# A change to a kernel

A Trainium2 kernel in Tile. Each change is traced through the code before it is run; then its result is given, and at the end why.

## The inputs

From the reference program:

~~~python
kernel_name = 'mk_gnn_resnorm_d1_gnn_r8_658456'
_drawn_inputs = setup_inputs
def setup_inputs(seed: int=0):
    np.random.seed(seed)
    _w = jnp.asarray
    def _rec_inputs():
        import jax
        import jax.numpy as jnp
        _gk = jax.random.key(seed)
        x = -0.0005121 + 1.001 * jax.random.normal(jax.random.fold_in(_gk, 1), (12500, 64), jnp.float32)
        src = jax.random.randint(jax.random.fold_in(_gk, 2), (400000,), 0, 12500, jnp.int32)
        dst = jnp.minimum((12500 * jax.random.uniform(jax.random.fold_in(_gk, 3), (400000,)) ** 2.0).astype(jnp.int32), 99999)
        _o = jnp.argsort(dst, stable=True)
        src = src[_o]
        dst = dst[_o]
        edge_attr_64 = -9.77346e-05 + 0.999888 * jax.random.normal(jax.random.fold_in(_gk, 12), (400000, 64), jnp.float32)
        return (x, src, dst, edge_attr_64)
    x, src, dst, edge_attr_64 = _rec_inputs()
    def _L0_gnn_setup():
        import jax, jax.numpy as jnp
        import numpy as np
        N_NODES = 6250
        N_EDGES = 100000
        NDIM_IN = 64
        EDIM = 64
        NDIM_OUT = 64
        key = jax.random.key(seed)
        ks = jax.random.split(key, 8)
        def xav(k, shape):
            fan_in, fan_out = (shape[0], shape[-1])
            std = np.sqrt(2.0) * np.sqrt(2.0 / (fan_in + fan_out))
            return jax.random.normal(k, shape, dtype=jnp.float32) * std
        return {'nfeats': jax.random.normal(ks[0], (N_NODES, NDIM_IN), dtype=jnp.float32), 'efeats': jax.random.normal(ks[1], (N_EDGES, EDIM), dtype=jnp.float32), 'W_ne': xav(ks[2], (NDIM_IN + EDIM, NDIM_OUT)), 'W_attn': xav(ks[3], (2 * NDIM_IN + EDIM, 1)), 'b_attn': jnp.zeros((1,), dtype=jnp.float32), 'W_out': xav(ks[4], (NDIM_IN + NDIM_OUT, NDIM_OUT)), 'src': jax.random.randint(ks[5], (N_EDGES,), 0, N_NODES, dtype=jnp.int64 if jax.config.jax_enable_x64 else jnp.int32), 'dst': jax.random.randint(ks[6], (N_EDGES,), 0, N_NODES, dtype=jnp.int64 if jax.config.jax_enable_x64 else jnp.int32)}
    _L0_gnn_all = _L0_gnn_setup()
    _L0_gnn_in = {k: v for k, v in _L0_gnn_all.items() if k in ('W_ne', 'W_attn', 'b_attn', 'W_out')}
    del _L0_gnn_all
    return {'x': x, 'src': src, 'dst': dst, 'edge_attr_64': edge_attr_64, 'L0_gnn_W_ne': _L0_gnn_in['W_ne'], 'L0_gnn_W_attn': _L0_gnn_in['W_attn'], 'L0_gnn_b_attn': _L0_gnn_in['b_attn'], 'L0_gnn_W_out': _L0_gnn_in['W_out']}
def setup_inputs(seed=0):
    import zlib
    import numpy as np
    out = dict(_drawn_inputs(seed))
    spreads = {}
    factors = {}
    for name, (base, spread) in spreads.items():
        noise = np.random.default_rng([zlib.crc32(name.encode()), seed]).standard_normal(out[name].shape)
        drawn = base * np.exp(spread * noise) if base else spread * noise
        out[name] = jnp.asarray(drawn.astype(out[name].dtype))
    for name, factor in factors.items():
        out[name] = (out[name] * factor).astype(out[name].dtype)
    return out
~~~

## The kernel

This version passes the check below. Parts that the changes do not touch are left out, as marked.

~~~python
from contextlib import ExitStack, nullcontext
import concourse.bass as bass
import concourse.tile as tile
from concourse import mybir
from concourse.bass import ds
from concourse.masks import make_identity
from concourse._compat import with_exitstack
F32 = mybir.dt.float32
I32 = mybir.dt.int32
AF = mybir.ActivationFunctionType
OP = mybir.AluOpType
AX = mybir.AxisListType
P = 128
T = 4
# ... lines 15 to 22 left out
BG = 32
BIG = 6
LOWS = 6
SG = 4
BS = 16
HQ = 4
EW = 65
ZB = 8
# ... lines 31 to 41 left out
NBC = 4
# ... lines 43 to 47 left out
def sorted_path(ctx, tc, x, dst, idx, edge, w_ne, w_attn, b_attn, w_out, out, flag):
    nc = tc.nc
    N, D = x.shape
    E = edge.shape[0]
    NB = (N + P - 1) // P
    NFULL = N // P
    TAIL = N - NFULL * P
# ... lines 55 to 58 left out
    within = "a destination is a node"
# ... lines 60 to 73 left out
    while left > 0:
# ... lines 75 to 82 left out
    chunk_sizes = [n for n, many in CHUNKS for _ in range(many)]
    chunk_ends = {sum(chunk_sizes[:c + 1]): n for c, n in enumerate(chunk_sizes)}
    assert HC * ND == P and HC * D <= 512 and sum(chunk_sizes) == DG == NODS[-1][0] and all(a in chunk_ends for a in begins[1:])
    def nodes_of(g):
        return next(n for upto, n in NODS if g < upto)
# ... lines 88 to 92 left out
    edges_ = sorted({*begins, *(upto for upto, _ in NODS)})
# ... lines 94 to 155 left out
    held = const.tile([1, 4], F32, name="held")
# ... lines 157 to 159 left out
    feats = loop.enter_context(tc.tile_pool(name="feats", bufs=ZB))
    tiny = loop.enter_context(tc.tile_pool(name="tiny", bufs=2))
    psum = loop.enter_context(tc.tile_pool(name="psum", bufs=2, space=bass.MemoryType.PSUM))
    def cut(bank, *widths):
        at, out_ = 0, []
# ... lines 165 to 170 left out
    slots, w_edge, alpha, win, ysum, scrap = cut(fixed, S, D, T * BG, SG * S, SG * T, 8)
# ... lines 172 to 174 left out
    win = win.rearrange("p (g s) -> p g s", g=SG)
    ysum = ysum.rearrange("p (g t) -> p g t", g=SG)
# ... lines 177 to 194 left out
        at = slice(a, b)
# ... lines 196 to 210 left out
    def listed(k):
# ... lines 212 to 217 left out
        for a in range(0, G - last, SG if k == 0 else G):
            b = min(a + (SG if k == 0 else G), G - last)
# ... lines 220 to 235 left out
    def edges(g0, n):
        ze = feats.tile([P, SG, T, D], F32, name="ze", bufs=3)
# ... lines 238 to 245 left out
    def gather(g0, n, srcs, b0, plain):
        zx = feats.tile([P, SG, T, EW + D], F32, name="zx")
# ... lines 248 to 257 left out
    def ahead_of(g0, n, b0):
        Sk = widths[starts.index(b0)]
        ze = early.pop(g0) if g0 in early else edges(g0, n)
        wrow = tiny.tile([P, SG, S], F32, name="wrow")[:, :, 0:Sk]
# ... lines 262 to 270 left out
    def scores(g0, n, zx, drel, b0, plain):
# ... lines 272 to 277 left out
        pr = feats.tile([P, SG, T, D], F32, name="pr", bufs=1)
        nc.vector.tensor_tensor(pr[0:r, 0:n], ze[0:r, 0:n],
                                w_edge[0:r].unsqueeze(1).to_broadcast([r, n, T, D]), op=OP.mult)
        nc.vector.tensor_reduce(ysum[0:r, 0:n], pr[0:r, 0:n], axis=AX.X, op=OP.add)
        if plain:
            nc.vector.tensor_tensor(pr[:, 0:n], zx[:, 0:n, :, 1:EW],
                                    w_src.unsqueeze(1).unsqueeze(1).to_broadcast([P, n, T, D]), op=OP.mult)
            nc.vector.tensor_reduce(zx[:, 0:n, :, 0], pr[:, 0:n], axis=AX.X, op=OP.add)
        nc.vector.tensor_tensor(ysum[0:r, 0:n], ysum[0:r, 0:n], zx[0:r, 0:n, :, 0], op=OP.add)
        hot = work.tile([P, SG, T, S], BF16, name="hot", bufs=HB)[:, :, :, 0:Sk]
# ... lines 288 to 291 left out
        at = pr[:, :, :, 0:Sk]
        nc.vector.tensor_tensor(at[0:r, 0:n], hot[0:r, 0:n],
                                win[0:r, 0:n, 0:Sk].unsqueeze(2).to_broadcast([r, n, T, Sk]), op=OP.mult)
        sdst = tiny.tile([P, SG, T], F32, name="sdst")
# ... lines 296 to 300 left out
        of = edge[g0 * GE:(g0 + n) * GE, :]
# ... lines 302 to 327 left out
    def spare():
        return psum.tile([P, SG, P], F32, name="pg", bufs=4).rearrange("p a b -> p (a b)")
# ... lines 330 to 334 left out
    def look_rows(g0, n, loads):
# ... lines 336 to 338 left out
        pr = feats.tile([P, SG, T, D], F32, name="pr", bufs=1)
        total = tiny.tile([P, 2, EACH, T], F32, name="total")[:, :, 0:n]
        nc.vector.tensor_tensor(pr[:, 0:n], ed[:, 0:n], w_edge.unsqueeze(1).to_broadcast([P, n, T, D]), op=OP.mult)
        nc.vector.tensor_reduce(total[:, 0], pr[:, 0:n], axis=AX.X, op=OP.add)
        at = pr[:, SG - 1].rearrange("p t f -> p (t f)")[:, 0:n * T * many].rearrange("p (g t n) -> p g t n", g=n, n=many)
# ... lines 344 to 350 left out
    def look_scores(g, found):
        pr = feats.tile([P, SG, T, D], F32, name="pr", bufs=1)
        hits = pr.rearrange("p g t f -> p (g t f)")[:, 0:T * NB].rearrange("p (t h) -> p t h", t=T)
# ... lines 354 to 360 left out
    def dense_counts(g):
# ... lines 362 to 371 left out
        to = psum.tile([P, SG, P], F32, name="pg", bufs=4).rearrange("p a b -> p (a b)")[:, 0:wide]
# ... lines 373 to 375 left out
    def dense_sum(g, to):
        _, vs = nc.values_load_multi_w_load_instructions(
            rel[0:1, g:g + 1], engines=(EngineType.DVE,), min_val=0, max_val=ND - nodes_of(g),
            skip_runtime_bounds_check_because=within)
        at = counts[:, :, ds(vs[0], nodes_of(g))]
# ... lines 381 to 391 left out
    def node_of(g):
        _, vs = nc.values_load_multi_w_load_instructions(
# ... lines 394 to 410 left out
    def node_products(g0):
        pairs = psum.tile([P, SG, P], F32, name="pg", bufs=4).rearrange("p a b -> p (a b)")
# ... lines 413 to 417 left out
    def node_pick(g0, pairs):
        pr = feats.tile([P, SG, T, D], F32, name="pr", bufs=1)
        mine = pr[:, 0:2].rearrange("p g t f -> p (g t) f")
# ... lines 421 to 432 left out
        at = accd[0:D, ds(node_of(g0), ND)]
        nc.vector.tensor_tensor(at, at, z, op=OP.add)
# ... lines 435 to 441 left out
        line = tiny.tile([1, 2, P], F32, name="line", bufs=1)
# ... lines 443 to 446 left out
    def neighbours(k, d=None):
        g0, G = (starts[k], sizes[k]) if d is None else (begins[d], ROUNDS[d])
        d3 = d3s[k % 2] if d is None else d3d
# ... lines 450 to 465 left out
    def between(k, d=None):
        d3 = d3s[k % 2] if d is None else d3d
        k = k if d is None else NK + d
# ... lines 469 to 475 left out
        same = rows.tile([P, P + 1], F32, name="same", bufs=2)
        nc.scalar.activation(same, step, AF.Relu, bias=1.0)
# ... lines 478 to 491 left out
    def softmax(k, about, carry, d=None):
        G = sizes[k] if d is None else ROUNDS[d]
        first = carry is None
        meets = d == DB - 1
        R = HQ * G
        step, same, pen, mask = about[0:4]
# ... lines 498 to 501 left out
        if d is None and k and G < BS:
# ... lines 503 to 506 left out
        elif d is not None:
            nc.vector.memset(top[:, 0:1], FLOOR)
            nc.vector.memset(den[:, 0:1], 0.0)
        if d is not None:
# ... lines 511 to 524 left out
        yield
# ... lines 526 to 530 left out
        yield
# ... lines 532 to 553 left out
        yield
# ... lines 555 to 558 left out
        yield
# ... lines 560 to 568 left out
        if not first:
            both_ = scrap[0:1, 0:1]
            nc.vector.tensor_scalar(both_, rts[:, 0:1], den[:, 0:1], None, op0=OP.add)
            part = tiny.tile([1, 1], F32, name="part")
            nc.vector.reciprocal(part, both_)
            keep = tiny.tile([1, 1], F32, name="keep")
            nc.scalar.activation(keep, part, AF.Copy, scale=den[:, 0:1])
            to_col(ini[:, 2:3], keep.to_broadcast([1, P]))
            fac = ini[:, 2:3]
        if d is None and first:
# ... lines 579 to 590 left out
        if d is not None:
# ... lines 592 to 594 left out
    def weights(g0, n, hot, b0):
# ... lines 596 to 598 left out
        w = work.tile([P, SG, T, S], F32, name="w", bufs=4)[:, :, :, 0:Sk]
# ... lines 600 to 604 left out
    def bank(k):
        return psum.tile([P, SG, P], F32, name="pg", bufs=4)[:, :, 0:widths[k]]
    def products(k, pg, zx, w, groups, r=P):
# ... lines 608 to 616 left out
    def add_in(g0, n, pg, b0, fac):
        Sk = widths[starts.index(b0)]
        _, vs = nc.values_load_multi_w_load_instructions(
            d0i[0:1, g0:g0 + n], engines=(EngineType.DVE,), min_val=0, max_val=RING - 1,
            skip_runtime_bounds_check_because=within)
        for g in range(n):
            if g == 0 and fac is not None:
# ... lines 624 to 628 left out
    before = ExitStack()
# ... lines 630 to 637 left out
    for c0 in range(0, NB, CB):
        c1 = min(c0 + CB, NB)
        f1 = min(c1, NFULL)
        xt = xall[:, c0:c1, :]
        if c1 > NFULL:
            nc.vector.memset(xt[:, NFULL - c0:NB - c0, :], 0.0)
            nc.sync.dma_start(out=xt[0:TAIL, NFULL - c0, 1:EW], in_=x[NFULL * P:N, :])
# ... lines 645 to 663 left out
    with before:
# ... lines 665 to 681 left out
        with tc.manual_schedule(engines={EngineType.DVE, EngineType.Pool, EngineType.Activation, EngineType.PE, EngineType.SP}):
            lots0 = [(g0, SG) for g0 in range(DG, DG + sizes[0], SG)]
# ... lines 684 to 687 left out
            psd = psum.tile([P, SG, P], F32, name="pg", bufs=4)[0:NB, 0, :]
# ... lines 689 to 703 left out
            for g0 in range(0, NG, 3 * P):
                n = min(3 * P, NG - g0)
                pb = psum.tile([P, SG, P], F32, name="pg", bufs=4).rearrange("p k n -> p (k n)")
# ... lines 707 to 744 left out
            for c, (a, b) in enumerate(((starts[1], DG), (DG, begins[-2]))):
# ... lines 746 to 753 left out
    pwt = psum.tile([P, SG, P], F32, name="pg", bufs=4)
    nc.tensor.transpose(pwt[0:D, 0, :], wne, ident)
    for h in range(2):
        nc.scalar.dma_start(out=twice[h * D:(h + 1) * D, h * D:(h + 1) * D], in_=w_out[0:D, :])
    wt = work.tile([P, NBC // 2, P], F32, name="xtt", bufs=2)[0:D]
    nc.vector.tensor_copy(wt[:, 0, :], pwt[0:D, 0, :])
    nc.tensor.matmul(pwt[:, 1, 0:D], wt[:, 0, :], wout[:, 1, :], start=True, stop=True)
    nc.vector.tensor_copy(both, pwt[:, 1, 0:D])
    for g in range(2):
        nc.tensor.matmul(pwt[g * D:(g + 1) * D, 2, 0:D], wt[:, 0, D:P], wout[:, 1, :], start=True, stop=True)
    nc.vector.tensor_copy(edge_both, pwt[:, 2, 0:D])
    def late_of(k):
        nc.vector.tensor_scalar(lates[:, k:k + 1], d0b[:, starts[k] + sizes[k] - 1:starts[k] + sizes[k]],
                                float(S - RING - cleaned[-1] * P), None, op0=OP.add)
    def raised():
        worst = tiny.tile([P, 4], F32, name="worst")
        bad = tiny.tile([P, 4], F32, name="bad")
        for i, (col, op) in enumerate(((fars, OP.max), (ups, OP.max), (lates, OP.max), (earlies, OP.min))):
            nc.vector.tensor_reduce(worst[:, i:i + 1], col, axis=AX.X, op=op)
        nc.vector.tensor_scalar(bad[:, 0:3], worst[:, 0:3], 0.0, None, op0=OP.is_gt)
        nc.vector.tensor_scalar(bad[:, 3:4], worst[:, 3:4], 0.0, None, op0=OP.is_lt)
        pbad = psum.tile([P, SG, P], F32, name="pg", bufs=4)[0:1, 0, 0:4]
        nc.tensor.matmul(pbad, ones_col, bad, start=True, stop=True)
        some = tiny.tile([1, 1], F32, name="some")
        nc.vector.tensor_reduce(some, pbad, axis=AX.X, op=OP.max)
        nc.vector.tensor_scalar(some, some, 1.0, None, op0=OP.min)
        nc.vector.tensor_copy(flag, some)
    def size_of(c0):
        return {0: DBL, DBL: NBC - DBL}.get(c0, min(NBC, NB - c0))
    def sums_of(c0, j):
        a0 = c0 * P % RING + j * P
        return acc[:, a0:a0 + P] if c0 else accd[:, j * P:(j + 1) * P]
    def finish0(c0):
        pxt = psum.tile([P, NBC, P], F32, name="pg", bufs=4)
        for j in range(size_of(c0)):
            nc.tensor.transpose(pxt[0:D, j, :], xall[:, c0 + j, 1:EW], ident)
        return c0, pxt
    def finish1(c0, pxt):
        n = size_of(c0)
        assert n % 2 == 0
        xtt = work.tile([P, NBC // 2, P], F32, name="xtt", bufs=2)
        for h in range(2):
            nc.scalar.activation(xtt[h * D:(h + 1) * D, 0:n // 2, :],
                                 pxt[0:D, 0:n, :].rearrange("p (j h) q -> p h j q", h=2)[:, h], AF.Copy)
        return c0, xtt
    def x_part(c0, xtt, po, opens):
        for j in range(0, size_of(c0), 2):
            nc.tensor.matmul(po[:, j:j + 2, :], xtt[:, j // 2, :], twice, start=opens and j == 0, stop=False,
                             skip_group_check=True)
    def unwrap(c0):
        if c0 and c0 * P % RING == 0:
            nc.vector.tensor_tensor(acc[:, 0:S], acc[:, 0:S], acc[:, RING:RING + S], op=OP.add)
            if c0 * P + RING < N:
                nc.vector.memset(acc[:, RING:RING + S], 0.0)
    def front(c0, xtt, po, opens):
        x_part(c0, xtt, po, opens)
        return c0, po
    def behind_front(c0, po):
        unwrap(c0)
        for j in range(size_of(c0)):
            nc.tensor.matmul(po[:, j, :], sums_of(c0, j), both, start=False, stop=True,
                             skip_group_check=True)
        return c0, po
    def finish2(c0, xtt):
        n = size_of(c0)
        unwrap(c0)
        po = psum.tile([P, NBC, P], F32, name="pg", bufs=4)[:, 0:n, 0:D]
        x_part(c0, xtt, po, True)
        for j in range(n):
            nc.tensor.matmul(po[:, j, :], sums_of(c0, j), both, start=False, stop=bool(c0), skip_group_check=True)
            if not c0:
                nc.tensor.matmul(po[:, j, :], acce[:, j * P:(j + 1) * P], edge_both, start=False, stop=True,
                                 skip_group_check=True)
        if c0:
            cleaned.append(c0 + n)
        return c0, po
    def finish3(c0, po, more=True):
        n = size_of(c0)
        nf = min(n, NFULL - c0)
        a0 = c0 * P % RING
        if c0 == DBL:
            nc.vector.tensor_tensor(accd[:, 0:DN], accd[:, 0:DN], acc[:, 0:DN], op=OP.add)
# ... lines 836 to 852 stand in the diff
        if nf:
            nc.sync.dma_start(out=out[c0 * P:(c0 + nf) * P, :].rearrange("(b p) f -> p b f", p=P),
                              in_=yo[:, 0:nf, :])
        if n > nf:
            nc.scalar.dma_start(out=out[NFULL * P:N, :], in_=yo[0:TAIL, n - 1, :])
    cleaned = [0]
    due = [[] for _ in sizes]
    k = 0
    for c0 in (DBL, *range(NBC, NB, NBC)):
        share = min(1.0, (c0 + size_of(c0)) * P / N) ** 0.5
        need = E * share + LATE * (E * share * (1.0 - share)) ** 0.5 + GE / 4
        while k + 1 < len(sizes) and starts[k + 1] * GE < need:
            k += 1
        due[k].append(c0)
    with loop:
        carry = None
        done = []
        lots = [[(g0, min(SG, b0 + G - g0)) for g0 in range(b0, b0 + G, SG)] for b0, G in zip(starts, sizes)]
        for k, parts in enumerate(ENDS, len(sizes) - len(ENDS)):
            lots[k] = [(starts[k] + sum(parts[:i]), n) for i, n in enumerate(parts)]
        flat = [(g0, n, b0) for b0, lot in zip(starts, lots) for g0, n in lot]
        follows = {flat[i][0]: flat[i + 1] for i in range(len(flat) - 1)}
        sums = []
        def add_up(most=SG * BG):
            while sums and most:
                g0, n, pg, b0, fac = sums.pop(0)
                add_in(g0, n, pg, b0, fac)
                most -= 1
                k = starts.index(b0)
                if g0 + n == b0 + sizes[k]:
                    done.extend(due[k])
        later, behind = [], []
        def some_products():
            if later:
                k, g0, n, zx, w, b0, fac, g, pg = later[0]
                pg = bank(k) if pg is None else pg
                upto = min(n, g + SG // 2)
                products(k, pg, zx, w, range(g, upto))
                later[0][7:] = [upto, pg]
                if upto == n:
                    later.pop(0)
                    behind.append((g0, n, pg, b0, fac))
        looks, counting, open_counts = list(range(DG)), [], []
        seen, dense_carry, resolved_at, at_rest = [], None, None, []
        loads = rows_again = None
        def alike(todo):
            n = 0
            while n < min(EACH, len(todo)) and not (n and todo[n] in edges_) and not (n and todo[n] in chunk_ends):
                n += 1
            return [todo.pop(0) for _ in range(n)]
        def drawn(steps, between_):
            for n in range(4):
                next(steps)
                between_(n)
            try:
                next(steps)
                assert False
            except StopIteration as end:
                return end.value
        with tc.manual_schedule(engines={EngineType.PE, EngineType.DVE, EngineType.Activation, EngineType.SP}):
            ready, turns = {}, []
            resting, batch_looks, batch_counts = None, [], []
            for k in range(2):
                as_floats(k, lists[k])
                ready[k] = slots_of(k)
            about = between(0)
            at_ends(*about)
            nc.scalar.dma_start(out=wins[0], in_=wks[0])
            ahead_of(*flat[0])
            turned_x, ready_x, open_ = finish0(DBL), None, None
            block0 = edges_of = chunk_of = opened = fac_d = dense = summed = shared = None
            for k, G in enumerate(sizes):
                b0 = starts[k]
                final = k + 1 == len(sizes)
                srcs, drel = lists.pop(k), ready.pop(k)
                more = k + 2 < len(sizes)
                if more:
                    lists[k + 2] = listed(k + 2)
                if k + 1 < len(sizes):
                    neighbours(k + 1)
# ... lines 933 to 935 left out
                for i, (g0, n) in enumerate(lots[k]):
# ... lines 937 to 947 left out
                    if k == 0 and i == len(lots[k]) - 1:
                        for j in range(1, NW):
                            m = min(P, NG - j * P)
                            nc.sync.dma_start(out=wins[j][0:m, :], in_=wks[j][0:m])
                    if dense and i == 1:
                        next(dense[0])
                    hot = scores(g0, n, tiles[i], drel, b0, k == 0)
                    if i == 0:
                        if chunk_of is not None:
                            opened = node_products(chunk_of)
                        if edges_of or batch_looks or chunk_of is not None:
                            shared = spare()
                        if edges_of:
                            summed = edge_products(*edges_of, shared)
                    if dense and i == 0:
                        dense[1].append(lines_of(*dense[1])[4])
                        next(dense[0])
                    elif dense and i == 1:
                        next(dense[0])
                    elif dense and i == 2:
                        try:
                            next(dense[0])
                            assert False
                        except StopIteration as end:
                            fac_d, dense_carry = end.value
                        d = dense[2]
                        if fac_d is not None:
                            fac_c = tiny.tile([P, 1], F32, name="fac_c", bufs=1)
                            nc.scalar.activation(fac_c, fac_d, AF.Copy)
                            fac_d, fac_at = fac_c, (begins[d], k)
                        if d + 1 < DB:
                            for c in range(2):
                                nc.scalar.activation(held[:, c:c + 1], dense_carry[c], AF.Copy)
                            dense_carry = held[:, 0:1], held[:, 1:2]
                            neighbours(0, d + 1)
                        nc.scalar.activation(kept[:, :, kept_at(begins[d]):kept_at(begins[d]) + ROUNDS[d]], alpha[:, :, 0:ROUNDS[d]], AF.Copy)
                        counting.extend(range(begins[d], begins[d + 1]))
                        at_ends(*about)
                    elif dense and i == 3:
                        about = lines_of(*about)
                        after = between(k + 1)
                        dense = None
                    parts.append((g0, n, tiles[i], hot))
                    if k and i == 1 and (batch_looks or batch_counts or dense):
                        add_up()
                    if k and i < min(2, len(batch_looks)):
                        turns.append(look_turn(rows_ahead.pop(0)))
                        if i + 1 < len(batch_looks):
                            rows_ahead.append(look_row(batch_looks[i + 1]))
                    if k and i == 1 and batch_looks:
                        seen.append((batch_looks[0], look_products(turns.pop(0), shared)))
                    if k == 1 and i == 1:
                        nc.vector.memset(counts, 0.0)
                    if k and i == 2 and batch_looks:
                        look_rows(batch_looks[0], len(batch_looks), loads)
                    if k and i == 1 and batch_counts:
                        open_counts.append(dense_counts(batch_counts[0]))
                    if i == 3 and batch_counts:
                        rows_again = dense_edges(batch_counts[0], len(batch_counts), "ep", False)
                    if open_ and i == (0 if final or chunk_of is not None else 1):
                        finish3(*open_)
                        open_ = None
                    if i == 0:
                        if not dense:
                            about = lines_of(*about)
                        if turned_x:
                            ready_x, turned_x = finish1(*turned_x), None
                        if due[k] and not final:
                            nc.vector.tensor_scalar(earlies[:, k:k + 1], d0b[:, starts[k + 1]:starts[k + 1] + 1],
                                                    -float((due[k][-1] + size_of(due[k][-1])) * P), None, op0=OP.add)
                    if i == (0 if final else 1):
                        if more:
                            as_floats(k + 2, lists[k + 2])
                        if k + 1 < len(sizes) and not dense:
                            after = between(k + 1) if not k or resting is None else between(k, resting)
                    if resolved_at is not None and not looks and not counting and not batch_counts and k >= resolved_at + 1:
                        if i == 1 and block0 is None:
                            block0 = finish0(0)
                        elif i == 2 and block0:
                            block0 = finish2(*finish1(*block0))
# ... lines 1028 to 1033 stand in the diff
                        raised()
                        fronts = [front(*ready_x, pps[:, T * BS:T * BS + NBC * D].rearrange("p (j d) -> p j d", d=D), True)]
                        c0 = ready_x[0] + NBC
                        assert NB - NBC // 2 <= c0 < NB
                        x1 = finish1(*finish0(c0))
                        fronts.append(front(*x1, pps[:, T * BS + 2 * P + D:512].rearrange("p (j d) -> p j d", d=D), False))
                node_z = None
                def dense_step(n):
                    nonlocal opened, summed, resolved_at, node_z
                    if n == 0 and opened:
                        opened = node_pick(*opened)
                    if n == 0 and summed:
                        edge_sum(*summed)
                        summed = None
                    if seen:
                        look_scores(*seen.pop(0))
                    if n == 0:
                        while open_counts:
                            dense_sum(*open_counts.pop(0))
                    if n == 2 and behind:
                        sums.append(behind.pop(0))
                    add_up(1)
                    for _ in range(2 if n == 0 else 1):
                        some_products()
                    if n == 0 and opened:
                        node_z = node_turn(*opened, shared)
                    if n == 1 and node_z:
                        node_sum(*node_z)
                        if node_z[0] + chunk_sizes[-1] == DG:
                            resolved_at = k
                        opened = node_z = None
                    if n < 2 and n + 1 < len(batch_looks):
                        if n == 1:
                            turns.append(look_turn(rows_ahead.pop(0)))
                        seen.append((batch_looks[n + 1], look_products(turns.pop(0), spare())))
                    if n > 1 and n - 1 < len(batch_counts):
                        open_counts.append(dense_counts(batch_counts[n - 1]))
                fac, carry = drawn(softmax(k, about, carry), dense_step)
                if open_counts:
                    dense_sum(*open_counts.pop(0))
                if fac_d is not None and k > fac_at[1]:
                    at = node_of(fac_at[0])
                    for a1 in (accd[:, ds(at, 1)], acce[:, ds(at, 1)]):
                        nc.vector.tensor_scalar(a1, a1, fac_d, None, op0=OP.mult)
                    fac_d = None
                while later:
                    some_products()
                if final:
                    nc.scalar.activation(scrap_row[:, 0:1], ones_row[:, 0:1], AF.Sqrt)
                    lasts = [(g0, n, zx, weights(g0, n, hot, b0)) for g0, n, zx, hot in parts]
                assert not seen and (not final or not open_counts)
                sums.extend(behind)
                behind.clear()
                if final:
                    for i, (g0, n, zx, w) in enumerate(lasts):
                        pg = bank(k)
                        products(k, pg, zx, w, range(n), rows_of(g0, n))
                        sums.append((g0, n, pg, b0, fac if i == 0 else None))
                    break
                add_up()
                edges_of = chunk_of = None
                if batch_counts:
                    edges_of = (batch_counts[0], len(batch_counts), rows_again,
                                dense_weights(batch_counts[0], len(batch_counts)))
                    if batch_counts[-1] + 1 in chunk_ends:
                        chunk_of = batch_counts[-1] + 1 - chunk_ends[batch_counts[-1] + 1]
                if after and resting is None:
                    about = after
                    at_ends(*about)
                if done and ready_x:
                    assert done.pop(0) == ready_x[0]
                    open_, ready_x = finish2(*ready_x), None
                if not ready_x and cleaned[-1] < NB:
                    turned_x = finish0(cleaned[-1])
                late_of(k)
                if resting is not None:
                    assert not dense and (resting + 1 < DB or cleaned[-1] >= 2 * NBC)
                    for c in range(2):
                        nc.scalar.activation(held[:, 2 + c:3 + c], carry[c], AF.Copy)
                    carry = held[:, 2:3], held[:, 3:4]
                    at_ends(*after)
                for i, (g0, n, zx, hot) in enumerate(parts):
                    w = weights(g0, n, hot, b0)
                    if i == 1:
                        while open_counts:
                            dense_sum(*open_counts.pop(0))
                    if i < NOW:
                        pg = bank(k)
                        products(k, pg, zx, w, range(n))
                        sums.append((g0, n, pg, b0, fac if i == 0 else None))
                    else:
                        later.append([k, g0, n, zx, w, b0, None, 0, None])
                if resting is not None:
                    dense_about = list(after)
                    dense = softmax(k, dense_about, dense_carry, resting), dense_about, resting
                    next(dense[0])
                    about = between(k + 1)
                if more:
                    ready[k + 2] = slots_of(k + 2)
            add_up()
# ... lines 1134 to 1141 stand in the diff
    E = edge.shape[0]
    NB = (N + P - 1) // P
    NFULL = N // P
    TAIL = N - NFULL * P
    NG = idx.shape[0]
    NSLOT = U + LOOK
    RW = D + 2
    AW = D + RW
    const = ctx.enter_context(tc.tile_pool(name="const", bufs=1))
    dram = ctx.enter_context(tc.tile_pool(name="dram", bufs=1, space=bass.MemoryType.DRAM))
    ident = const.tile([P, P], F32, name="ident")
    make_identity(nc, ident)
    attn = const.tile([P, 3 * D], F32, name="attn")
    nc.sync.dma_start(out=attn, in_=w_attn.rearrange("k o -> o k").to_broadcast([P, 3 * D]))
    b_col = const.tile([P, 1], F32, name="b_col")
    nc.sync.dma_start(out=b_col, in_=b_attn.unsqueeze(0).to_broadcast([P, 1]))
    wne = const.tile([P, D], F32, name="wne")
    nc.scalar.dma_start(out=wne[0:D, :], in_=w_ne[D:2 * D, :])
    nc.scalar.dma_start(out=wne[D:2 * D, :], in_=w_ne[0:D, :])
    wout = const.tile([D, 2, D], F32, name="wout")
    nc.scalar.dma_start(out=wout, in_=w_out.rearrange("(h k) o -> k h o", h=2))
    w_edge = attn[:, 2 * D:3 * D].unsqueeze(1)
    part = const.tile([P, 1], F32, name="part")
    nc.gpsimd.iota(part, pattern=[[0, 1]], base=0, channel_multiplier=1,
                   allow_small_or_imprecise_dtypes=True)
    blkbase = const.tile([P, NB + 1], F32, name="blkbase")
    nc.gpsimd.iota(blkbase, pattern=[[P, NB + 1]], base=0, channel_multiplier=0,
                   allow_small_or_imprecise_dtypes=True)
    negslot = const.tile([P, 1], F32, name="negslot")
    nc.vector.tensor_scalar(negslot, part, -FAR, None, op0=OP.mult)
    blk_col = const.tile([P, 1], F32, name="blk_col")
    nc.vector.tensor_scalar(blk_col, part, -float(NB), None, op0=OP.add)
    acc = const.tile([P, NB + 1, AW], F32, name="acc")
    nc.gpsimd.memset(acc, 0.0)
    st = const.tile([P, NB + 1, 3], F32, name="st")
    nc.vector.memset(st[:, :, 0:2], 0.0)
    nc.vector.memset(st[:, :, 2:3], FLOOR)
    table = dram.tile([NB * P, RW], F32, name="table")
    xt = const.tile([P, NB, RW], F32, name="xt")
    nc.vector.memset(xt[:, NFULL:NB, :], 0.0)
    nc.vector.memset(xt[:, :, D + 1:D + 2], 1.0)
    CB = 14
    with tc.tile_pool(name="pre", bufs=2) as pre:
        for c0 in range(0, NB, CB):
            c1 = min(c0 + CB, NB)
            f1 = min(c1, NFULL)
            n = c1 - c0
            if f1 > c0:
                nc.sync.dma_start(
                    out=xt[:, c0:f1, 0:D],
                    in_=x[c0 * P:f1 * P, :].rearrange("(b p) f -> p b f", p=P))
            if c1 > NFULL:
                nc.sync.dma_start(out=xt[0:TAIL, NFULL, 0:D], in_=x[NFULL * P:N, :])
            for k, to in ((0, xt[:, c0:c1, D]), (1, st[:, c0:c1, 0])):
                prod = pre.tile([P, CB, D], F32, name="prod")
                nc.vector.tensor_tensor(
                    prod[:, :n, :], xt[:, c0:c1, 0:D],
                    attn[:, k * D:(k + 1) * D].unsqueeze(1).to_broadcast([P, n, D]), op=OP.mult)
                nc.vector.tensor_reduce(to, prod[:, :n, :], axis=AX.X, op=OP.add)
            nc.scalar.dma_start(
                out=table[c0 * P:c1 * P, :].rearrange("(b p) f -> p b f", p=P),
                in_=xt[:, c0:c1, :])
    nc.vector.tensor_scalar(st[:, 0:NB, 0], st[:, 0:NB, 0], b_col, None, op0=OP.add)
    nc.vector.tensor_scalar(st[:, 0:NB, 1], st[:, 0:NB, 0], SLOPE, None, op0=OP.mult)
    first_k = const.tile([P, 1], F32, name="first_k")
    end_k = const.tile([P, 1], F32, name="end_k")
    off_col = const.tile([P, 1], F32, name="off_col")
    total = const.tile([1, 1], I32, name="total")
    NJ = (NG + P - 1) // P
    NGF = E // GE
    with tc.tile_pool(name="rng", bufs=1) as rng, \
            tc.tile_pool(name="rngp", bufs=1, space=bass.MemoryType.PSUM) as rngp:
        dg = rng.tile([P, NJ, GE], I32, name="dg")
        gmin = rng.tile([P, NJ], F32, name="gmin")
        gmax = rng.tile([P, NJ], F32, name="gmax")
        nc.vector.memset(gmin, 1e9)
        nc.vector.memset(gmax, -1e9)
        j1 = NGF // P
        rest = NGF - j1 * P
        nc.sync.dma_start(out=dg[:, 0:j1, :],
# ... lines 1222 to 1238 left out
        nc.vector.tensor_scalar(lo, part, float(P), None, op0=OP.mult)
        nc.vector.tensor_scalar(hi, part, float(P), float(P - 1), op0=OP.mult, op1=OP.add)
# ... lines 1241 to 1281 left out
    tiny = ctx.enter_context(tc.tile_pool(name="tiny", bufs=4))
# ... lines 1283 to 1358 left out
    def sums(psum, i, b, corr, wt):
        pg = psum.tile([P, AW], F32, name="pg", bufs=1)
# ... lines 1361 to 1365 left out
        nc.vector.scalar_tensor_tensor(ab, ab, corr, pg, op0=OP.mult, op1=OP.add)
    with tc.tile_pool(name="psum", bufs=2, space=bass.MemoryType.PSUM) as psum:
# ... lines 1368 to 1373 left out
        with tc.For_i(0, n_items, U):
            nc.vector.tensor_scalar(kk, kk, float(U), None, op0=OP.add)
            entries(psum, ent_next)
            with tc.manual_schedule():
                ahead = scores(psum, 0)
                weighed = summed = None
                for i in range(U):
# ... lines 1381 to 1385 left out
                    if summed is not None:
# ... lines 1387 to 1389 left out
                    if weighed is not None:
                        summed = sums(psum, *weighed)
                    weighed = (i, b, corr, wt)
                add(*summed)
                add(*sums(psum, *weighed))
            nc.vector.tensor_copy(ent, ent_next)
    with tc.tile_pool(name="fin", bufs=2) as fin, \
            tc.tile_pool(name="finp", bufs=2, space=bass.MemoryType.PSUM) as finp:
        NBC = 4
        for c0 in range(0, NB, NBC):
            n = min(NBC, NB - c0)
            bs = slice(c0, c0 + n)
            rden = fin.tile([P, NBC], F32, name="rden")
            nc.vector.tensor_scalar(rden[:, :n], acc[:, bs, AW - 1], 1e-30, None, op0=OP.max)
            nc.vector.reciprocal(rden[:, :n], rden[:, :n])
            gn = fin.tile([P, NBC, 2 * D], F32, name="gn")
            nc.vector.tensor_tensor(gn[:, :n, :], acc[:, bs, 0:2 * D],
                                    rden[:, :n].unsqueeze(2).to_broadcast([P, n, 2 * D]), op=OP.mult)
            pgt = finp.tile([P, NBC, P], F32, name="pgt")
            pxt = finp.tile([D, NBC, P], F32, name="pxt")
# ... lines 1410 to 1412 left out
            gt = fin.tile([P, NBC, P], F32, name="gt")
            nc.scalar.activation(gt[:, :n, :], pgt[:, :n, :], AF.Copy)
            xtt = fin.tile([D, NBC, P], F32, name="xtt")
            nc.scalar.activation(xtt[:, :n, :], pxt[:, :n, :], AF.Copy)
            pz = finp.tile([D, NBC, P], F32, name="pz")
            nc.tensor.matmul(pz[:, :n, :], wne, gt[:, :n, :], start=True, stop=True)
            zt = fin.tile([D, NBC, P], F32, name="zt")
            nc.vector.tensor_copy(zt[:, :n, :], pz[:, :n, :])
            po = finp.tile([P, NBC, D], F32, name="po")
            for j in range(n):
                nc.tensor.matmul(po[:, j, :], xtt[:, j, :], wout[:, 0, :], start=True, stop=False)
                nc.tensor.matmul(po[:, j, :], zt[:, j, :], wout[:, 1, :], start=False, stop=True)
            yv = fin.tile([P, NBC, D], F32, name="yv")
            nc.vector.scalar_tensor_tensor(yv[:, :n, :], po[:, :n, :], 0.0, xt[:, bs, 0:D],
                                           op0=OP.max, op1=OP.add)
            stat = fin.tile([P, 2, NBC], F32, name="stat")
# ... lines 1429 to 1433 left out
            sq = fin.tile([P, NBC, D], F32, name="sq")
            nc.scalar.activation(sq[:, :n, :], yv[:, :n, :], AF.Square)
            nc.vector.tensor_reduce(stat[:, 1, :n], sq[:, :n, :], axis=AX.X, op=OP.add)
# ... lines 1437 to 1443 left out
            f1 = min(c0 + n, NFULL)
# ... lines 1445 to 1448 left out
            if c0 + n > NFULL:
                nc.sync.dma_start(out=out[NFULL * P:N, :], in_=yv[0:TAIL, NFULL - c0, :])
# ... lines 1451 to 1463 left out
):
# ... lines 1465 to 1469 left out
    odd = nc.values_load(flag[0:1, 0:1], min_val=0, max_val=1,
                         skip_runtime_bounds_check_because="it is zero or one")
# ... lines 1472 to 1482 left out
        held = np.full(full * GE - (n - GE), -1, dst.dtype)
# ... lines 1484 to 1513 left out
~~~

## The check

Each version is built for the chip and then run in the instruction-level simulator with its race detector on. The run must end, and the outputs must be finite and agree with the reference within bounds. A version can fail by a data race, a semaphore race, a deadlock, NaN or inf, wrong values, a read of memory that it has not written, or a refusal by the build. The simulator fills memory that was never written with NaN and refuses most reads of bytes that still belong to an earlier tile. Tile gives a tile its slot at its first write; tiles of one tag take their slots in the order in which the code first writes them, while other ready work may be reordered; a deadlock over slots is found when the kernel is built.

## Change 1, to the kernel above

~~~diff
--- before.py
+++ after.py
@@ -836,17 +836,23 @@
             nc.vector.memset(acc[:, 0:DN], 0.0)
         if c0 and c0 * P + RING < N:
             nc.vector.memset(acc[:, a0:a0 + n * P], 0.0)
+        for _ in normed(c0, po, n, nf, more):
+            pass
+    def normed(c0, po, n, nf, more, sq=None):
         nc.vector.scalar_tensor_tensor(po, po, 0.0, xall[:, c0:c0 + n, 1:EW], op0=OP.max, op1=OP.add)
         mean = tiny.tile([P, NBC], F32, name="mean")[:, 0:n]
         nc.vector.tensor_reduce(mean, po, axis=AX.X, op=OP.add)
         nc.vector.scalar_tensor_tensor(po, mean.unsqueeze(2).to_broadcast([P, n, D]), -1.0 / D, po, op0=OP.mult, op1=OP.add)
-        sq = feats.tile([P, SG, T, D], F32, name="pr", bufs=1)[:, 0]
+        if sq is None:
+            sq = feats.tile([P, SG, T, D], F32, name="pr", bufs=1)[:, 0]
         nc.scalar.activation(sq[:, 0:n, :], po, AF.Square)
+        yield
         var = tiny.tile([P, NBC], F32, name="var")[:, 0:n]
         nc.vector.tensor_reduce(var, sq[:, 0:n, :], axis=AX.X, op=OP.add)
         nc.scalar.activation(var, var, AF.Sqrt, scale=1.0 / D, bias=eps_col)
         if more:
             nc.scalar.activation(scrap_row[:, 0:1], ones_row[:, 0:1], AF.Exp)
+        yield
         nc.vector.reciprocal(var, var)
         yo = work.tile([P, NBC, D], F32, name="yo", bufs=2)
         nc.vector.tensor_tensor(yo[:, 0:n, :], po, var.unsqueeze(2).to_broadcast([P, n, D]), op=OP.mult)
@@ -1028,6 +1034,14 @@
                         elif i == 3 and block0:
                             finish3(*block0)
                             block0 = ()
+                    if final and i == 0:
+                        add_up()
+                        while later:
+                            some_products()
+                        sums.extend(behind)
+                        behind.clear()
+                    if final and i == 2:
+                        add_up()
                     if final and i == 1:
                         assert block0 == ()
                         late_of(k)
@@ -1134,8 +1148,15 @@
             assert done == [c0 for c0, _ in fronts] and open_ is None
             for part in fronts:
                 behind_front(*part)
-        for part in fronts:
-            finish3(*part, more=False)
+        squares = feats.tile([P, SG, T, D], F32, name="pr", bufs=1)
+        last_two = [normed(c0, po, size_of(c0), min(size_of(c0), NFULL - c0), False, squares[:, i])
+                    for i, (c0, po) in enumerate(fronts)]
+        for _ in range(2):
+            for part in last_two:
+                next(part)
+        for part in last_two:
+            for _ in part:
+                pass
 def general_path(ctx, tc, x, dst, idx, edge, w_ne, w_attn, b_attn, w_out, out):
     nc = tc.nc
     N, D = x.shape
~~~

### Trace

1. The diff, hunk by hunk.
 - Hunk 1 splits `finish3` after its ring memsets. The norm becomes the generator `normed(c0, po, n, nf, more, sq=None)`, with yields after `Square` and after the optional `Exp`. It touches tags `mean`, `var` (tiny, 2), `pr` (feats, 1), `yo` (work, 2), PSUM view `po` and the stores.
 - Hunk 2 acts in the final round. At i == 0 it runs `add_up()`, drains `later`, and moves `behind` to `sums`; at i == 2 it runs `add_up()`. It touches `pg` (4 banks), `acc`, `w`, `zx`, `sums`, `done`.
 - Hunk 3 replaces the last two `finish3` calls by one `pr` tile `squares` and two interleaved `normed` generators.

2. Does the ordinary `finish3` still do everything? `for _ in normed(...): pass` exhausts the generator, so square, variance, square root, reciprocal, multiply and stores are all emitted in the old order. `c0, po, n, nf, more` are passed in; `xall`, `eps_col`, `out`, `TAIL` come from the closure. `a0` is used only by the memset before the split. Nothing is lost here.

3. Hunk 3 skips the opening part of `finish3`. Which writes vanish? N = 12500 gives NB = 98, NFULL = 97, TAIL = 84. The assert `NB - NBC // 2 <= c0 < NB` with blocks of four fixes the last c0 at 96, so the fronts are 92 and 96. Neither is DBL, since DBL is the first partial block below 4, so the `accd` merge does not apply. The second clearing needs `c0 * P + RING < N`: 92 * 128 = 11776, so it would need RING < 724. RING's value is left out. Even if the clearing applied, `acc` has no reader in the printed code after `behind_front`, so leaving it out changes no output.

4. Arguments for the two fronts. For c0 = 92, n = 4 and nf = min(4, 5) = 4. For c0 = 96, n = 2 and nf = 1, so `if n > nf` stores 84 rows from `yo[0:TAIL, 1, :]`. The views of `pps` are columns 64 to 320 (4 blocks of 64) and 384 to 512 (2 blocks). Both match their n.

5. Generator stepping. First `next` on each: ReLU plus residual, mean, centring, Square. Second: `var` reduce and Sqrt. The final `for` runs from the reciprocal to the stores. Live tiles at the widest point are two `mean`, two `var` and then two `yo`, against two buffers for each tag. Is a third ever needed? No, only two fronts exist, and earlier holders have their last readers emitted already. No slot cycle forms.

6. `squares` is [P, 4, 4, 64]; `squares[:, 0]` and `squares[:, 1]` are disjoint [P, 4, 64] views. Each Square writes `[:, 0:n]` and its reduce reads the same `[:, 0:n]`, so for n = 2 no unwritten byte is read. The one `pr` slot is first written after all earlier `pr` users were emitted, and one tile serves both fronts. The tile is created inside `with loop:`, while feats is open. Had each generator taken its own `pr`, the second Square would have had to wait for the slot until after the first reduce; the shared tile removes that wait.

7. Does interleaving make a PSUM collision? Both `po` views lie in the one `pps` bank, and now ScalarE may read view 0 while VectorE works on view 1. The Trainium skill's PSUM page says two engines on one bank and quadrant collide even at disjoint columns. Both views are slices of one tile, and the framework serialises same-bank accesses by two engines within a tensor, so a wait stands between them. The block is outside `tile_critical`. Each VectorE instruction with two tensor inputs has one PSUM tensor input (`po`) with the other in SBUF, and its output is fp32. Both operands are legal.

8. Hunk 2, state on entering the final round. The previous round ended with i < NOW products in `sums` and the rest in `later` with `pg = None`; `behind` was cleared. By the new block at i == 0, `open_` has been through `finish3` and `turned_x` through `finish1`, both printed above it, so their `pg` banks have last readers emitted. Then `add_up()` emits the readers of the NOW banks. All four banks can come free before the first drained product.

9. Drain loop. `some_products` handles SG // 2 = 2 groups a call: a lot of four goes g = 0..2, then 2..4, pops, and lands in `behind`. `later[0][7:] = [upto, pg]` retains nine fields, so the loop terminates. The `k` inside is local to the helper, so the outer round number survives. `w` and `zx` were written in the previous round by `weights` and the gathers; moving their reads earlier shortens their lifetimes.

10. Can `pg` run out before the i == 2 `add_up`? At i == 1 `raised()` takes `pbad`, and VectorE must read it before its i == 2 additions. If four banks were held by drained lots, that would be a cycle. A round has at most BS = 16 groups, so with SG = 4 four lots; with NOW at least 1 at most three are drained. ENDS and NOW are left out, so an unusual split cannot be counted. With three held, `pbad` takes the fourth; its last reader is the reduce inside `raised()`. `finish0(c0)` then needs a bank, and slots come from the free pool, so `pbad`'s bank serves and no drained one is needed. With two held there is a further spare. On the printed evidence no cycle closes.

11. If the final round has fewer than three lots, i == 2 never comes. Then `dense_step` calls `add_up(1)` four times, n = 0 to 3, while `later` and `behind` are empty; up to three sums drain there too. Afterwards `lasts` takes banks while the closing `add_up()` consumes in order. VectorE does not wait there on a later product before releasing an earlier bank.

12. Values. Does moving additions ahead of softmax break rescaling? The first lot of the previous round carries its own `fac` and stays first in `sums`; drained lots carry None. The final round's `fac` is attached to its own first lot, appended after softmax, so all previous additions still precede that scaling. If `fac` is `ini[:, 2:3]`, reading it before the final softmax rewrites it is the safe direction.

13. Ring and bookkeeping. `finish3(*open_)` at i == 0 comes before the first `add_up`, the same relative order as before. `done` grows in the same FIFO order, and nothing pops it in the final round, so `assert done == [c0 for c0, _ in fronts]` sees the same list. `behind_front` still follows the closing `add_up()`, so its matmuls read complete sums; the front's PE work at i == 1 does not read `acc`.

14. Weighing. The riskiest new access is the run of drained `pg` banks held across `raised()`; the printed lot size and the additions at i == 0 leave a bank, with NOW and ENDS unseen. The shared `pps` bank in hunk 3 is closed by same-tensor bank tracking. No certain fault stands, so the forecast is a pass.

Verdict before the run: it passes the check (chance of passing: 86 in 100).

### Result

The version passed the check. It also gave the right result on a Trainium2 chip.

## Why change 1 passed

A near version deadlocked:

~~~text
DeadlockException: Deadlock detected!
Tile pg_27888 (needed by I-27889, InstMatmult from kernel.py::776) is waiting for a slot of tag 'pg' (without tag= or offset=, a tile's tag is its name) of pool 'psum' (bufs=4); all of that tag's slots are held by pg_27645, pg_27672, pg_27813, pg_27838.
If the tiles on a line above must be live at the same time, raise bufs= for their tag or give some of them another tag.
  line 1527, in kernel: with tile.TileContext(nc) as tc:
~~~

From that version to this one:

~~~diff
--- before.py
+++ after.py
@@ -839,10 +839,11 @@
         for _ in normed(c0, po, n, nf, more):
             pass
-    def normed(c0, po, n, nf, more):
+    def normed(c0, po, n, nf, more, sq=None):
         nc.vector.scalar_tensor_tensor(po, po, 0.0, xall[:, c0:c0 + n, 1:EW], op0=OP.max, op1=OP.add)
         mean = tiny.tile([P, NBC], F32, name="mean")[:, 0:n]
         nc.vector.tensor_reduce(mean, po, axis=AX.X, op=OP.add)
         nc.vector.scalar_tensor_tensor(po, mean.unsqueeze(2).to_broadcast([P, n, D]), -1.0 / D, po, op0=OP.mult, op1=OP.add)
-        sq = feats.tile([P, SG, T, D], F32, name="pr", bufs=1)[:, c0 // NBC % 2] if not more else feats.tile([P, SG, T, D], F32, name="pr", bufs=1)[:, 0]
+        if sq is None:
+            sq = feats.tile([P, SG, T, D], F32, name="pr", bufs=1)[:, 0]
         nc.scalar.activation(sq[:, 0:n, :], po, AF.Square)
         yield
@@ -1035,4 +1036,5 @@
                             block0 = ()
                     if final and i == 0:
+                        add_up()
                         while later:
                             some_products()
@@ -1147,5 +1149,7 @@
             for part in fronts:
                 behind_front(*part)
-        last_two = [normed(c0, po, size_of(c0), min(size_of(c0), NFULL - c0), False) for c0, po in fronts]
+        squares = feats.tile([P, SG, T, D], F32, name="pr", bufs=1)
+        last_two = [normed(c0, po, size_of(c0), min(size_of(c0), NFULL - c0), False, squares[:, i])
+                    for i, (c0, po) in enumerate(fronts)]
         for _ in range(2):
             for part in last_two:
~~~

The change could most easily have broken in the `pg` tag, which has four slots. In the final round at i == 0 it drains `later`. Each drained lot keeps a bank until `add_in` reads it, and the next `add_up()` after the drain comes only at i == 2. In between, at i == 1, `raised()` needs a bank for `pbad`.

The line that keeps this right is the `add_up()` before `while later:`. It emits the readers of the products already in `sums`, so their banks can be released before `pbad` is first written.

The near version lacks that line. Counting printed lines puts `kernel.py::776` at `nc.tensor.matmul(pbad, ones_col, bad, start=True, stop=True)`. The message shows all four slots held: likely two older banks left in `sums` (pg_27645, pg_27672) and two drained ones (pg_27813, pg_27838). Their additions stand later in VectorE's fixed order, at i == 2, behind VectorE's own read of `pbad`, so nothing can free a slot.

The deciding rule is the slot wait with `bufs=4`, from the message, together with the order that the code fixes under `manual_schedule`. With the early `add_up()`, likely only the two drained banks are still held, which leaves one for `pbad` and one for `finish0(c0)`.

The trace in hindsight. The forecast was right, and steps 8 and 10 decided it: the early `add_up()` frees the older banks and `pbad` still finds one. The recounts hold: NB 98, NFULL 97, TAIL 84, `pps` columns 64 to 320 and 384 to 512, and nine fields in a `later` entry.

Step 10 left NOW and ENDS open because they are not printed. The pass settles that the slots suffice, and the near message likely shows two older and two drained banks. Step 3 left RING open; the right result settles that the dropped clearing does no harm. Step 6's remark on separate `pr` tiles is not settled: the near message names only `pg`, and a version with only that difference was not run.

To carry over. When a change issues held-back matmul products earlier under a manual schedule, count the PSUM slots whose readers come later in the code, and check that the next tile of that tag, even one in a helper such as `raised()`, still finds a slot.
